# A change to a kernel

A Trainium2 kernel in raw Bass. Each change is traced through the code before it is run; then its result is given, and at the end why.

## The inputs

From the reference program:

~~~python
kernel_name = 'mk_vit_tower_postln_d2_tok_img1024_r4_d6d796'
~~~

The reference program's inputs, by name, type and shape:

~~~text
x: float32 [16, 96, 96, 3]
L0_tok_W_proj: float32 [256, 768]
L0_tok_b_proj: float32 [256]
L0_tok_pos_emb: float32 [36, 256]
L0_attn_Wq: float32 [256, 256]
L0_attn_Wk: float32 [64, 256]
L0_attn_Wv: float32 [64, 256]
L0_attn_W1: float32 [1024, 256]
L0_attn_W2: float32 [256, 1024]
L0_ffn_fast_b: float32 [16, 16]
L0_ffn_w_fc: float32 [1024, 256]
L0_ffn_w_proj: float32 [256, 1024]
L0_ffn_u: float32 [1024, 16]
L0_ffn_v: float32 [16, 256]
L0_ffn_gate: float32 []
L1_attn_Wqkv: float32 [256, 768]
L1_attn_Wout: float32 [256, 256]
L1_ffn_ln_w: float32 [256]
L1_ffn_ln_b: float32 [256]
L1_ffn_router_w: float32 [256, 8]
L1_ffn_gate_w: float32 [8, 256, 512]
L1_ffn_up_w: float32 [8, 256, 512]
L1_ffn_down_w: float32 [8, 512, 256]
L1_ffn_sh_gate: float32 [256, 512]
L1_ffn_sh_up: float32 [256, 512]
L1_ffn_sh_down: float32 [512, 256]
~~~

## The kernel

This version passes the check below. Parts that the changes do not touch are left out, as marked.

~~~python
from contextlib import ExitStack
import numpy as np
import concourse.bass as bass
from concourse import mybir
ALU = mybir.AluOpType
# ... lines 6 to 11 stand in the diff
IMAGES = 16
SEQ = 36
TOK = IMAGES * SEQ
HALF = TOK // 2
PAD = 608
D = 256
DC = D // P
# ... lines 19 to 21 left out
HC = HID // P
HD = 16
KVW = 4 * HD
RANK = 16
TILE = 96
NT = TOK // TILE
TH = NT // 2
EXPERTS = 8
INNER = 512
IC = INNER // P
EW = 2 * DC * INNER + IC * D
SLOT = 128
PART = SLOT // 2
SLOTS = EXPERTS
STEPS = TOK // PART - 1
# ... lines 37 to 42 stand in the diff
for _name, _n in (("ident", P), ("cos", SEQ), ("sin", SEQ), ("odd", 2), ("causal", SEQ), ("iota", EXPERTS),
                  ("steps", STEPS), ("before", EXPERTS * EXPERTS), ("slot", SLOTS), ("tri", TILE), ("ones", P)):
    CONST[_name] = (_at, _n)
    _at += _n
CONSTS = _at
def program(nc, patches, w_patch, patch_bias, pos, qkv0, w1, w2, w_fc, w_proj, u, v, fast_b, gate, qkv1, w_out,
            ln_w, ln_b, ln_w_row, ln_b_row, router, experts, shared, consts, out):
    ctx = ExitStack()
    with ctx:
        def sb(name, shape, dt=F32):
            return ctx.enter_context(nc.sbuf_tensor(name, shape, dt))
        def sem(name):
            return ctx.enter_context(nc.semaphore(name))
        slot_in = nc.dram_tensor("slot_in", (SLOTS * SLOT, D), F32, kind="Internal").ap()
        slot_out = nc.dram_tensor("slot_out", (SLOTS * SLOT, D), F32, kind="Internal").ap()
        def next_place():
            return -(-nc.sbuf_base // 32) * 32
        ex_base = next_place()
        ex = sb("ex", [P, EXPERTS * EW])
        sh = sb("sh", [P, EW])
        def under(e, at, *shape):
            n = int(np.prod(shape))
# ... lines 65 to 71 stand in the diff
        w1_sb = under(6, 0, DC, HID)
        fc_nat = under(6, DC * HID, HC, D)
        def rounded_at(name, base, at, shape):
            return nc.alloc_sbuf_tensor_at(name, [P] + shape, F32R, offset=base + 4 * at)
        fcT = sb("fcT", [P, DC, HID], F32R)
        w2_sb = nc.alloc_sbuf_tensor_at("w2_sb", [P, HC, D], F32, offset=next_place())
        projT = sb("projT", [P, HC, D], F32R)
        x_hi = rounded_at("x_hi", ex_base, 3 * EW, [DC, TOK])
        x_lo = rounded_at("x_lo", ex_base, 3 * EW + DC * TOK, [DC, TOK])
        t4 = rounded_at("t4", ex_base, 3 * EW + 2 * DC * TOK, [TOK])
        r_lo = rounded_at("r_lo", ex_base, 6 * EW, [HC, TOK])
        uT = rounded_at("uT", ex_base, 2 * EW + DC * HID, [HID])
# ... lines 84 to 96 stand in the diff
        tm = sb("tm", [P, NT, D])
        cst = sb("cst", [P, CONSTS])
        small = sb("small", [P, 512])
        _s = [0]
        def sm(n):
            a = _s[0]
            _s[0] += n
            return small[:, a:a + n]
# ... lines 105 to 118 left out
        def const(name):
            a, n = CONST[name]
            return cst[:, a:a + n]
        ident, ones = const("ident"), const("ones")
# ... lines 123 to 129 stand in the diff
        mhalf, rstd2 = sm(NT), sm(TH)
        raws = [xT[:, :, :].rearrange("p a b -> p (a b)"), pT.rearrange("p t q i -> p (t q i)")]
# ... lines 132 to 142 stand in the diff
        shmid = big[:, 0:IC * TOK].rearrange("p (a b) -> p a b", a=IC)
        _b = IC * TOK
# ... lines 145 to 151 stand in the diff
        rank, npart, first = sm(NT), sm(NT), sm(NT)
        cnt, nslot, sstart, send = sm(8), sm(8), sm(8), sm(8)
        eslot = sm(SLOTS)
        posi = sb("posi", [P, NT], I32)
# ... lines 156 to 158 left out
        ps = ctx.enter_context(nc.psum_tensor("ps", [P, 8, 512], F32))
        def bank(i):
            return ps[:, i, :]
        L = {n: sem("in_" + n) for n in (
# ... lines 163 to 171 left out
        raw_out = sem("raw_out")
        swapped = sem("swapped")
# ... lines 174 to 194 stand in the diff
        hi_ready = sem("hi_ready")
        sq_ready = sem("sq_ready")
# ... lines 197 to 217 left out
        tern_out = sem("tern_out")
        u_ready = sem("u_ready")
# ... lines 220 to 225 stand in the diff
        score_t = sem("score_t")
        pos_ready = sem("pos_ready")
# ... lines 228 to 238 left out
        y_back = [sem(f"y_back{t}") for t in range(NT)]
# ... lines 240 to 248 left out
        def shared_bank(t):
            return 4 + t if t < EARLY else 1 + t - EARLY
# ... lines 251 to 262 stand in the diff
        def _(sp):
            for k in range(PC):
                sp.dma_start(pat_sb[:, k, :], patches[k]).then_inc(L[f"patches{k}"], 16)
            for dst, src in ((pbias[:], patch_bias), (pos_sb[:], pos), (u_sb[:], u), (v_sb[:], v), (fb_sb[:], fast_b),
                             (gate_sb[:], gate), (lnw[:], ln_w), (lnb[:], ln_b), (router_sb[:], router)):
                sp.dma_start(dst, src).then_inc(L["small"], 16)
            sp.dma_start(cst[:], consts).then_inc(L["consts"], 16)
            sp.dma_start(qkv0_sb, qkv0).then_inc(L["qkv0"], 16)
            sp.dma_start(proj_nat, w_proj).then_inc(L["proj"], 16)
            sp.dma_start(w2_sb[:], w2).then_inc(L["w2"], 16)
            sp.wait_ge(embedded, 4)
            sp.dma_start(w1_sb, w1).then_inc(L["w1"], 16)
            sp.dma_start(fc_nat, w_fc).then_inc(L["fc"], 16)
            sp.dma_start(qkv1_sb[:], qkv1).then_inc(L["qkv1"], 16)
            sp.dma_start(wo_sb[:], w_out).then_inc(L["wo"], 16)
            sp.dma_start(sh[:], shared).then_inc(L["shared"], 16)
            for e in (0, 1, 2, 6, 7, 3, 4, 5):
# ... lines 280 to 288 stand in the diff
            for s in range(SLOTS):
                sp.dma_start(slot_in[s * SLOT:(s + 1) * SLOT, :], zero).then_inc(slots_zero, 16)
            sp.wait_ge(scattered, 16 * NT)
            for s in range(SLOTS):
                sp.dma_start(slot_x[:, s, :], slot_in[s * SLOT:(s + 1) * SLOT, :]).then_inc(slot_ld[s], 16)
            for s in range(SLOTS):
                sp.wait_ge(y_out, s + 1)
                sp.dma_start(slot_out[s * SLOT:(s + 1) * SLOT, :], yout[:, s % 2, :]).then_inc(y_st[s % 2], 16)
            for H in range(2):
                sp.wait_ge(fin_ready, H + 1)
                sp.dma_start(out[H * HALF:(H + 1) * HALF, :].rearrange("(t p) d -> p t d", p=TILE),
                             fin[0:TILE, TH * H:TH * H + TH, :]).then_inc(s_out_dma, 16)
            sp.wait_ge(s_out_dma, 16 * 2)
        @block.gpsimd
# ... lines 303 to 314 stand in the diff
                    raw, swp = raws[H], swps[H]
                    pool.wait_ge(L["consts"], 16)
                    pool.wait_ge(swapped, n + 1)
                    q = raw[:, 0:2 * HALF]
                    q3 = q.rearrange("p (a t) -> p a t", t=SEQ)
                    nc.gpsimd.tensor_tensor(q3, q3, const("cos").unsqueeze(1).to_broadcast([P, 16, SEQ]),
                                            ALU.mult).then_inc(cos_done, 1)
# ... lines 322 to 325 left out
                    nc.gpsimd.tensor_tensor(qT[:, :, cols(H)], q.rearrange("p (a t) -> p a t", a=2),
                                            swp[:, 0:2 * HALF].rearrange("p (a t) -> p a t", a=2),
                                            ALU.add).then_inc(roped, 1)
                pool.wait_ge(k_roped, 2 * layer + 2)
                pool.wait_ge(roped, 2 * layer + 2)
                nc.gpsimd.memset(soft[:, 1, :, SEQ:64], 0.0).then_inc(vb_zero, 1)
            def rsqrt(n):
                pool.wait_ge(var_ready, n + 1)
                if n:
                    pool.wait_ge(tm_ready, n)
# ... lines 336 to 348 stand in the diff
            for i in range(2 * HC):
                pool.wait_ge(relu_ready, i + 1)
                if i >= 4:
                    pool.wait_ge(mid_ready, 2 * HC + i - 3)
                nc.gpsimd.tensor_tensor(squares[:, i % 4, :], relus[:, i % 4, :], relus[:, i % 4, :],
                                        ALU.mult).then_inc(sq_ready, 1)
            pool.wait_ge(tern_ready, HC + DC)
# ... lines 356 to 363 stand in the diff
            nc.gpsimd.memset(qT[:, :, TOK:PAD], 0.0).then_inc(pads_zero, 1)
            rope(1)
            pool.wait_ge(o_done, 2 * SETS)
            nc.gpsimd.memset(zero, 0.0).then_inc(zero_ready, 1)
# ... lines 368 to 373 left out
            pool.wait_ge(L["rows"], 32)
            pool.wait_ge(tm_ready, 6)
            B6 = [TILE, NT, D]
            nc.gpsimd.tensor_tensor(xe[0:TILE], xn[0:TILE], lnw_row[0:TILE, :].unsqueeze(1).to_broadcast(B6),
                                    ALU.mult).then_inc(xe_sum, 1)
            pool.wait_ge(xe_sum, 1)
            nc.gpsimd.tensor_tensor(xe[0:TILE], xe[0:TILE], lnb_row[0:TILE, :].unsqueeze(1).to_broadcast(B6),
                                    ALU.add).then_inc(xe_sum, 1)
            pool.wait_ge(slots_zero, 16 * SLOTS)
            for t in range(NT):
                pool.wait_ge(pos_ready, 1)
                pool.wait_ge(xe_ready, t + 1)
                pool.indirect_dma_start(slot_in, bass.IndirectOffsetOnAxis(ap=posi[0:TILE, t:t + 1], axis=0),
                                        xe[0:TILE, t, :], None).then_inc(scattered, 16)
# ... lines 388 to 398 left out
        def _(act):
            def rope_in(layer, H):
# ... lines 401 to 404 left out
                for i in range(4):
                    act.wait_ge(qk_done, 4 * n + i + 1)
# ... lines 407 to 456 stand in the diff
                                     scale=0.5).then_inc(up_act, 1)
            def attention(layer):
                rope_in(layer, 0)
                rope_in(layer, 1)
                keys_in(layer, 0)
                if layer == 0:
# ... lines 463 to 482 stand in the diff
                if r < 4:
                    dst = fcT[:, r // 2, (r % 2) * 512:(r % 2) * 512 + 512]
                else:
                    dst = projT[:, 2 * (r - 4):2 * (r - 4) + 2, :].rearrange("p a b -> p (a b)")
                nc.scalar.activation(dst, bank(r % 4), ACT.Copy).then_inc(tern_out, 1)
            def x_high(H):
                for m in range(2):
                    act.wait_ge(fm_done, 2 * H + m + 1)
                    nc.scalar.activation(x_hi[:, m, cols(H)], ps[:, 4 + 2 * H + m, 0:HALF],
                                         ACT.Copy).then_inc(x_hi_ready, 1)
# ... lines 493 to 497 left out
            for r in range(2):
                act.wait_ge(r_done, r + 1)
                nc.scalar.activation(uT[:, r * 512:(r + 1) * 512], bank(r), ACT.Copy).then_inc(r_out, 1)
            for H in range(2):
                act.wait_ge(r_done, 3 + 2 * H)
                nc.scalar.activation(t1[:, cols(H)], ps[0:RANK, 2, 0:HALF], ACT.Copy).then_inc(r_out, 1)
                act.wait_ge(r_done, 4 + 2 * H)
                nc.scalar.activation(t4[:, cols(H)], ps[:, 3, 0:HALF], ACT.Copy).then_inc(t_hi_ready, 1)
                for i in range(HC * H, HC * H + HC):
# ... lines 507 to 509 left out
                    nc.scalar.activation(relus[:, i % 4, :], ps[:, i % 4, 0:HALF], ACT.Relu,
                                         scale=fc_scale[:, i % HC:i % HC + 1]).then_inc(relu_ready, 1)
                    act.wait_ge(relu_ready, i + 1)
                    nc.scalar.activation(r_hi[:, i % HC, cols(H)], relus[:, i % 4, :],
                                         ACT.Square).then_inc(hi_ready, 1)
# ... lines 515 to 520 stand in the diff
                    nc.scalar.activation(score[0:TILE, :], lmax[0:TILE, :], ACT.Tanh, scale=0.5).then_inc(score_t, 1)
                act.wait_ge(up_done, 4 * HC + 2 * i + 1)
                nc.scalar.activation(shmid[:, i % IC, cols(i // IC)], ps[:, 2 * (i % 2), 0:HALF], ACT.Tanh,
                                     scale=0.5).then_inc(sh_act, 1)
            def tokens_out(s):
# ... lines 526 to 528 left out
                nc.scalar.activation(xsT[:, s % 2, :, :], bank(0)[:, 0:2 * SLOT].rearrange("p (c t) -> p c t", c=DC),
                                     ACT.Copy).then_inc(xs_out, 1)
            def gate_tanh(s):
# ... lines 532 to 534 left out
                nc.scalar.activation(mids[:, s % 2, :], bank(1 + 2 * (s % 2)), ACT.Tanh, scale=0.5).then_inc(th_done, 1)
# ... lines 536 to 538 left out
            for s in range(SLOTS):
# ... lines 540 to 542 left out
                nc.scalar.activation(hmT[:, s % 2, :, :], bank(5).rearrange("p (c t) -> p c t", c=IC),
                                     ACT.Copy).then_inc(hmT_out, 1)
# ... lines 545 to 553 left out
        def _(dve):
            chain = [0]
            def link(ins):
                chain[0] += 1
                ins.then_inc(dve_step, 1)
                dve.wait_ge(dve_step, chain[0])
            V = nc.vector
            dve.wait_ge(L["small"], 16 * 9)
            for i in range(4):
                H, m = i // 2, i % 2
                dve.wait_ge(embedded, i + 1)
                V.scalar_tensor_tensor(
                    hT[:, m, cols(H)].rearrange("p (b t) -> p b t", t=SEQ),
                    ps[:, i, 0:HALF].rearrange("p (b t) -> p b t", t=SEQ), pbias[:, m:m + 1],
                    pos_sb[:, m, :].unsqueeze(1).to_broadcast([P, 8, SEQ]), ALU.add, ALU.add).then_inc(h_ready, 1)
            def ternary_scale(nat, half, nhalf, scale, name):
                dve.wait_ge(L[name], 16)
# ... lines 571 to 574 left out
            def ternary(nat, half, nhalf, b, scratch_read):
# ... lines 576 to 580 left out
                V.scalar_tensor_tensor(nat[:, b, :], nat[:, b, :], half[:, b:b + 1], scratch,
                                       ALU.is_gt, ALU.subtract).then_inc(tern_ready, 1)
            def rope_mid(layer, H):
# ... lines 584 to 590 left out
                dve.wait_ge(L["consts"], 16)
                V.tensor_tensor(s4, s4, const("sin").unsqueeze(1).to_broadcast([P, 32, SEQ]),
                                ALU.mult).then_inc(sin_done, 1)
                k = raw[:, 2 * HALF:4 * HALF]
                k3 = k.rearrange("p (a t) -> p a t", t=SEQ)
                link(V.tensor_tensor(k3, k3, const("cos").unsqueeze(1).to_broadcast([P, 16, SEQ]), ALU.mult))
                dve.wait_ge(sin_done, n + 1)
# ... lines 598 to 649 stand in the diff
                    s = 1.0 if scale is None else scale(m)
                    V.scalar_tensor_tensor(xT[:, m, cols(H)], ps[:, model(n, H) + m, 0:HALF], s, hT[:, m, cols(H)],
                                           ALU.mult, ALU.add).then_inc(x_ready, 1)
            def moments(src, n, twice=False):
# ... lines 654 to 661 left out
                V.tensor_scalar(veps[0:TILE, :], mv[0:TILE, 1:2 * TH:2], EPS, None, ALU.add).then_inc(var_ready, 1)
# ... lines 663 to 665 left out
            def norm(n, H):
# ... lines 667 to 669 left out
                def rows(t):
# ... lines 671 to 693 left out
            def t_low(H):
                dve.wait_ge(t_hi_ready, H + 1)
                for g in (1, 3):
                    rows = slice(32 * g, 32 * g + 32)
# ... lines 698 to 747 left out
            def shared_gate(i):
# ... lines 749 to 752 left out
                V.scalar_tensor_tensor(m, m, 0.5, ps[:, 2 * (i % 2) + 1, 0:HALF], ALU.mult,
                                       ALU.mult).then_inc(mid_ready, 1)
            def experts_input(H):
                for m in range(2):
# ... lines 757 to 763 stand in the diff
            norm(2, 1)
            experts_input(1)
            shared_gate(1)
            T8 = [TILE, NT, EXPERTS]
# ... lines 768 to 772 left out
            V.tensor_reduce(lmax[0:TILE, :], t8(lg), AX.X, ALU.max).then_inc(route_s, 1)
# ... lines 774 to 778 left out
            for t in range(NT):
# ... lines 780 to 782 left out
                else:
                    dve.wait_ge(route_s, 1 + t)
                    V.tensor_tensor(ohsum[0:TILE, here], ohsum[0:TILE, (t - 1) * EXPERTS:t * EXPERTS],
                                    ohot[0:TILE, here], ALU.add).then_inc(route_s, 1)
# ... lines 787 to 867 left out
        def _(pe):
            mm, tr = nc.tensor.matmul, nc.tensor.transpose
            for k in range(PC):
                pe.wait_ge(L[f"wp{k}"], 16)
                pe.wait_ge(L[f"patches{k}"], 16)
# ... lines 873 to 878 left out
            def projections(layer, w, stage, between):
                for H in range(2):
                    if H and between:
                        between()
                    pe.wait_ge(h_ready, h_at(stage, H))
                    if H:
                        pe.wait_ge(raw_out, 4 * (2 * layer + 1))
                    for i in range(4):
                        for k in range(DC):
                            last = mm(ps[:, i, 0:HALF], w[:, k, i * P:(i + 1) * P], hT[:, k, cols(H)],
                                      start=(k == 0), stop=(k == DC - 1))
                        last.then_inc(qk_done, 1)
                pe.wait_ge(h_ready, h_at(stage, 1))
# ... lines 892 to 954 stand in the diff
                pe.wait_ge(raw_out, 8 * layer + 8)
                pe.wait_ge(pads_zero, 2 + layer)
                scores(n0)
                for s in range(SETS):
                    if s == 0:
                        pe.wait_ge(roped, 2 * layer + 2)
                    if s == 1:
                        pe.wait_ge(k_ready, 2 * layer + 2)
# ... lines 963 to 974 stand in the diff
                        if m == 0:
                            wait(k)
                        last = mm(ps[:, model(n, H) + m, 0:HALF], w[:, k, m * P:(m + 1) * P], src[:, k, cols(H)],
                                  start=(k == 0), stop=(k == depth - 1))
                    last.then_inc(down_done, 1)
            def token_major(n, H):
                pe.wait_ge(x_ready, 4 * n + 2 * H + 2)
                for t in range(TH):
                    for m in range(2):
                        at = (t % 2) * D + m * P
                        last = tr(ps[0:TILE, model(n, H) + t // 2, at:at + P],
                                  xT[:, m, H * HALF + t * TILE:H * HALF + (t + 1) * TILE], ident)
                last.then_inc(tm_done, 1)
# ... lines 988 to 993 left out
            pe.wait_ge(L["qkv0"], 16)
            pe.wait_ge(L["consts"], 16)
            pe.wait_ge(h_ready, 4)
            def first_up(i):
                H, m = i // HC, i % HC
                if i >= 4:
                    pe.wait_ge(mid_ready, i - 3)
                for k in range(DC):
                    last = mm(ps[:, i % 4, 0:HALF], w1_sb[:, k, m * P:(m + 1) * P], oT[:, k, cols(H)],
                              start=(k == 0), stop=(k == DC - 1))
# ... lines 1004 to 1016 stand in the diff
            down(0, 1, w2_sb, mid, HC, lambda k: pe.wait_ge(mid_ready, HC + k + 1), chunks=(0,))
            token_major(0, 0)
            down(0, 1, w2_sb, mid, HC, lambda k: None, chunks=(1,))
            def transpose_ternary(r):
# ... lines 1021 to 1023 left out
                for j in range(4):
                    if r < 4:
                        k, m = r // 2, 4 * (r % 2) + j
                        src = fc_nat[:, m, k * P:(k + 1) * P]
                    else:
                        k, m = 2 * (r - 4) + j // 2, j % 2
                        src = proj_nat[:, m, k * P:(k + 1) * P]
# ... lines 1031 to 1091 left out
            token_major(1, 1)
            def second_half_back():
                pe.wait_ge(tm_ready, 4)
                back(1, 1, tm)
# ... lines 1096 to 1106 stand in the diff
            back(2, 0, xn)
            def shared_up(i):
# ... lines 1109 to 1123 left out
            pe.wait_ge(L["shared"], 16)
# ... lines 1125 to 1158 left out
            def slot_up(s, part):
# ... lines 1160 to 1168 left out
                for g, at, k in steps:
                    into, begin = bank(1 + 2 * (s % 2) + g), at + k * INNER
# ... lines 1171 to 1216 left out
def constants():
    c = np.zeros((P, CONSTS), np.float32)
    def put(name, a):
        at, n = CONST[name]
# ... lines 1221 to 1237 left out
def kernel(x, L0_tok_W_proj, L0_tok_b_proj, L0_tok_pos_emb, L0_attn_Wq, L0_attn_Wk, L0_attn_Wv, L0_attn_W1,
# ... lines 1239 to 1245 left out
    def heads(w):
        return np.repeat(a(w).reshape(4, HD, D), 4, axis=0).reshape(D, D).T
# ... lines 1248 to 1250 left out
    rows = {
# ... lines 1252 to 1278 left out
    for name, v in rows.items():
        v = np.ascontiguousarray(v)
        arrays["in_" + name] = v
        args.append(nc.dram_tensor("in_" + name, v.shape, mybir.dt.from_np(v.dtype), kind="ExternalInput").ap())
    args.append(nc.dram_tensor("result", (TOK, D), F32, kind="ExternalOutput").ap())
# ... lines 1284 to 1286 left out
~~~

## The check

Each version is built for the chip and then run in the instruction-level simulator with its race detector on. The run must end, and the outputs must be finite and agree with the reference within bounds. A version can fail by a data race, a semaphore race, a deadlock, NaN or inf, wrong values, a read of memory that it has not written, or a refusal by the build. The simulator fills memory that was never written with NaN and refuses most reads of bytes that still belong to an earlier tile.

## Change 1, to the kernel above

~~~diff
--- before.py
+++ after.py
@@ -6,6 +6,7 @@
 ACT = mybir.ActivationFunctionType
 F32 = mybir.dt.float32
 F32R = mybir.dt.float32r
+BF16 = mybir.dt.bfloat16
 I32 = mybir.dt.int32
 AX = mybir.AxisListType
 P = 128
@@ -37,6 +38,8 @@
 assert SLOTS * PART >= TOK - PART
 SETS = 4
 EPS = 1e-5
+VSIZE = 2 * (IMAGES // 2) * 16 * (HD + 1)
+VAT = 2 * EW - VSIZE
 GATE0, UP0, DOWN0 = 0, DC * INNER, 2 * DC * INNER
 CONST = {}
 _at = 0
@@ -65,7 +68,9 @@
             flat = ex[:, e * EW + at:e * EW + at + n]
             return flat.rearrange("p (a b) -> p a b", a=shape[0])
         proj_nat = under(2, 0, DC, HID)
-        k8 = under(3, 0, DC * 8, TOK).rearrange("p (c h) t -> p c h t", c=DC)
+        k2 = under(3, 0, DC * 2, TOK).rearrange("p (c e) t -> p c e t", c=DC)
+        vflat = under(4, VAT, 1, VSIZE).rearrange("p o n -> p (o n)")
+        v17 = vflat.rearrange("p (q r h d) -> p q r h d", q=2, r=IMAGES // 2, h=16)
         pat_sb = under(6, 0, PC, TOK)
         wp_sb = under(6, PC * TOK, PC, D)
         qkv0_sb = under(6, PC * (TOK + D), DC, 2 * D + KVW)
@@ -84,13 +89,16 @@
         qkv1_sb = sb("qkv1_sb", [P, DC, 3 * D])
         wo_sb = sb("wo_sb", [P, DC, D])
         hT = sb("hT", [P, DC, PAD])
-        BIG = DC * PAD + 4 * TOK + 32 * SEQ
+        BIG = HC * TOK
         r_hi = rounded_at("r_hi", next_place(), 0, [HC, TOK])
         big = sb("big", [P, BIG])
         mid = big[:, 0:HC * TOK].rearrange("p (a b) -> p a b", a=HC)
         qT = big[:, 0:DC * PAD].rearrange("p (a b) -> p a b", a=DC)
-        pT = big[:, DC * PAD + 4 * TOK:BIG].rearrange("p (t q i) -> p t q i", t=16, q=2)
-        vbd = sb("vbd", [P, 2, IMAGES // 2, D])
+        mask_bf = nc.alloc_sbuf_tensor_at("mask_bf", [P, P + SEQ], BF16, offset=next_place() + 4 * 3744)
+        late = sb("late", [P, 4096])
+        osb = late[:, 1536:2560].rearrange("p (n r d) -> p n r d", n=2, r=2)
+        pflat = late[:, 2560:2560 + 32 * SEQ + 32]
+        pT = pflat[:, 0:32 * SEQ].rearrange("p (t q i) -> p t q i", t=16, q=2)
         soft = sb("soft", [P, 2, 32, 64])
         oT = sb("oT", [P, DC, TOK])
         xT = sb("xT", [P, DC, TOK])
@@ -123,7 +131,7 @@
         fc_scale, proj_scale = sm(HC), sm(DC)
         fc_half, fc_nhalf, proj_half, proj_nhalf = sm(HC), sm(HC), sm(DC), sm(DC)
         fc_rs = sm(HC)
-        smax, ssum, srec = sm(32), sm(32), sm(32)
+        smax, srec = sm(32), sm(32)
         stats_all, mv_all, veps_all, rstd_all = sm(6 * NT), sm(2 * NT), sm(NT), sm(NT)
         stats, mv, veps, rstd = stats_all[:, 0:6 * TH], mv_all[:, 0:2 * TH], veps_all[:, 0:TH], rstd_all[:, 0:TH]
         veps2 = sm(TH)
@@ -132,11 +140,10 @@
         swps = [tm[:, :, :].rearrange("p a b -> p (a b)")[:, 0:4 * HALF],
                 soft[:, 1, :, :].rearrange("p a b -> p (a b)")[:, 0:4 * HALF]]
         below = soft[:, :, :, :].rearrange("p a b c -> p (a b c)")[:, 0:2048]
-        vflat = vbd[:, :, :, :].rearrange("p a b c -> p (a b c)")
-        xn = vflat[:, 0:NT * D].rearrange("p (a b) -> p a b", a=NT)
-        xe = vflat[:, NT * D:2 * NT * D].rearrange("p (a b) -> p a b", a=NT)
-        lnw_row = vflat[:, 2 * NT * D:2 * NT * D + D]
-        lnb_row = vflat[:, 2 * NT * D + D:2 * NT * D + 2 * D]
+        xn = late[:, 0:NT * D].rearrange("p (a b) -> p a b", a=NT)
+        xe = late[:, NT * D:2 * NT * D].rearrange("p (a b) -> p a b", a=NT)
+        lnw_row = late[:, 2 * NT * D:2 * NT * D + D]
+        lnb_row = late[:, 2 * NT * D + D:2 * NT * D + 2 * D]
         sflat = soft[:, :, :, :].rearrange("p a b c -> p (a b c)")
         slot_x = sflat[:, 0:SLOTS * D].rearrange("p (a b) -> p a b", a=SLOTS)
         xsT = sflat[:, SLOTS * D:SLOTS * D + 2 * DC * SLOT].rearrange("p (n c t) -> p n c t", n=2, c=DC)
@@ -145,7 +152,7 @@
         mids = big[:, _b:_b + 2 * INNER].rearrange("p (n a) -> p n a", n=2)
         hmT = oT[:, :, :].rearrange("p a b -> p (a b)")[:, 0:2 * INNER].rearrange("p (n c t) -> p n c t", n=2, c=IC)
         yout = big[:, _b + 2 * INNER:_b + 2 * INNER + 2 * D].rearrange("p (n d) -> p n d", n=2)
-        zero = vflat[:, 2 * NT * D + 2 * D:2 * NT * D + 3 * D]
+        zero = late[:, 2 * NT * D + 2 * D:2 * NT * D + 3 * D]
         yt, fin = xn, xe
         lg, gt8, ohot, tmp8 = sm(48), sm(48), sm(48), sm(48)
         lmax, eidx, score, posf = sm(NT), sm(NT), sm(NT), sm(NT)
@@ -174,21 +181,17 @@
         cos_done = sem("cos_done")
         sin_done = sem("sin_done")
         roped = sem("roped")
-        k_zero = sem("k_zero")
+        v_again = sem("v_again")
         k_roped = sem("k_roped")
         k_ready = sem("k_ready")
         k_ready2 = sem("k_ready2")
-        v_done = sem("v_done")
-        v_out = sem("v_out")
         s_done = sem("s_done")
-        s_out = sem("s_out")
         s_sub = sem("s_sub")
         s_exp = sem("s_exp")
-        p_ready = sem("p_ready")
-        pt_done = sem("pt_done")
-        pt_out = sem("pt_out")
+        ring_full = sem("ring_full")
+        ring_free = sem("ring_free")
         o_done = sem("o_done")
-        o_out = sem("o_out")
+        o_norm = sem("o_norm")
         up_done = sem("up_done")
         up_act = sem("up_act")
         relu_ready = sem("relu_ready")
@@ -220,6 +223,9 @@
         r_done = sem("r_done")
         r_out = sem("r_out")
         vb_zero = sem("vb_zero")
+        v_ones = sem("v_ones")
+        p_pad = sem("p_pad")
+        mask_ready = sem("mask_ready")
         sh_act = sem("sh_act")
         route_done = sem("route_done")
         route_s = sem("route_s")
@@ -251,12 +257,23 @@
         def cols(H):
             return slice(H * HALF, (H + 1) * HALF)
         block = ctx.enter_context(nc.Block())
-        def key_places(H, groups):
-            k = raws[H][:, 2 * HALF:4 * HALF].rearrange("p (c t) -> p c t", c=DC)
-            for g in groups:
-                rows = slice(32 * g, 32 * g + 32)
-                for hh in range(2):
-                    yield k8[rows, :, 2 * g + hh, cols(H)], k[rows], const("odd")[rows, hh:hh + 1]
+        def keys(H):
+            return raws[H][:, 2 * HALF:4 * HALF].rearrange("p (c t) -> p c t", c=DC)
+        ring = {}
+        for _layer in range(2):
+            _steps = [("v", _layer, 0)] + ([("v", 1, 1)] if _layer else [])
+            for _s in range(SETS):
+                _n = SETS * _layer + _s
+                _steps += [("p", _n, r) for r in range(4)] + ([("o", _n - 1)] if _s else [])
+                if _layer and _s + 2 < SETS:
+                    _steps.append(("v", 1, _s + 2))
+            _steps.append(("o", SETS * _layer + SETS - 1))
+            for _step in _steps:
+                ring[_step] = len(ring)
+        def ring_bank(*step):
+            return 4 + ring[step] % 2
+        def values_at(n):
+            return ring[("v", n // SETS, n % SETS if n >= SETS else 0)] + 1
         def h_at(stage, H):
             return 4 * stage + 2 * H + 2
         @block.sync
@@ -280,9 +297,8 @@
                 if e == 2:
                     sp.wait_ge(down_done, 8)
                 if e == 3:
-                    sp.wait_ge(s_done, 2 * SETS)
+                    sp.wait_ge(o_done, 2 * SETS)
                 sp.dma_start(ex[:, e * EW:(e + 1) * EW], experts[e]).then_inc(in_ex[e], 16)
-            sp.wait_ge(o_done, 2 * SETS)
             sp.dma_start(lnw_row[0:TILE, :], ln_w_row).then_inc(L["rows"], 16)
             sp.dma_start(lnb_row[0:TILE, :], ln_b_row).then_inc(L["rows"], 16)
             sp.wait_ge(zero_ready, 1)
@@ -303,12 +319,20 @@
         def _(pool):
             nc.gpsimd.memset(hT[:, :, TOK:PAD], 0.0).then_inc(pads_zero, 1)
             nc.gpsimd.memset(qT[:, :, TOK:PAD], 0.0).then_inc(pads_zero, 1)
-            for g in range(4):
-                nc.gpsimd.memset(k8[:, :, 2 * g:2 * g + 2, :], 0.0).then_inc(k_zero, 1)
-            nc.gpsimd.memset(vbd[:, :, :, :], 0.0).then_inc(vb_zero, 1)
+            nc.gpsimd.memset(vflat, 0.0).then_inc(vb_zero, 1)
             nc.gpsimd.memset(soft[:, 0, :, SEQ:64], 0.0).then_inc(vb_zero, 1)
             nc.gpsimd.memset(mhalf, -0.5).then_inc(consts_set, 1)
+            nc.gpsimd.memset(pflat[:, 32 * SEQ:], 1.0).then_inc(p_pad, 1)
             pool.wait_ge(consts_set, 1)
+            pool.wait_ge(vb_zero, 2)
+            pool.wait_ge(p_pad, 1)
+            for hh in range(2):
+                nc.gpsimd.memset(v17[64 * hh:64 * hh + 64, :, :, hh:16:2, HD:HD + 1].rearrange(
+                    "p q r h d -> p (q r) h d"), 1.0).then_inc(v_ones, 1)
+                pool.wait_ge(v_ones, hh + 1)
+            pool.wait_ge(L["consts"], 16)
+            nc.gpsimd.tensor_copy(mask_bf[:, 0:P], ident).then_inc(mask_ready, 1)
+            nc.gpsimd.tensor_copy(mask_bf[:, P:P + SEQ], const("causal")).then_inc(mask_ready, 1)
             def rope(layer):
                 for H in range(2):
                     n = 2 * layer + H
@@ -336,13 +360,12 @@
                 nc.gpsimd.tensor_tensor(rstd[0:TILE, :], veps[0:TILE, :], mhalf[0:TILE, 0:TH],
                                         ALU.pow).then_inc(rstd_ready, 1)
             rope(0)
-            pool.wait_ge(s_done, SETS)
+            pool.wait_ge(o_done, SETS)
             nc.gpsimd.memset(fb4[:, :, :], 0.0).then_inc(fb_zero, 1)
             pool.wait_ge(fb_zero, 1)
             pool.wait_ge(L["small"], 16 * 9)
             nc.gpsimd.tensor_copy(fb4[:, :, 0:RANK],
                                   fb_sb[:, :].unsqueeze(1).to_broadcast([RANK, 4, RANK])).then_inc(fb_ready, 1)
-            pool.wait_ge(s_done, SETS)
             nc.gpsimd.memset(u4, 0.0).then_inc(u_zero, 1)
             for n in range(2):
                 rsqrt(n)
@@ -356,8 +379,11 @@
             nc.gpsimd.memset(soft[:, 0, :, SEQ:64], 0.0).then_inc(vb_zero, 1)
             pool.wait_ge(up_done, 4 * HC)
             pool.wait_ge(mid_ready, 4 * HC)
-            nc.gpsimd.memset(under(3, 0, 1, (2 * DC + 1) * TOK), 0.0).then_inc(k_zero, 1)
-            nc.gpsimd.memset(under(4, 0, 1, (HC + 1) * 4 * 32 + 4 * HALF), 0.0).then_inc(k_zero, 1)
+            nc.gpsimd.memset(vflat[:, 0:512], 0.0).then_inc(v_again, 1)
+            pool.wait_ge(v_again, 1)
+            for hh in range(2):
+                nc.gpsimd.memset(v17[64 * hh:64 * hh + 64, 0, 0:2, hh:16:2, HD:HD + 1], 1.0).then_inc(v_ones, 1)
+                pool.wait_ge(v_ones, hh + 3)
             for n in range(2, 4):
                 rsqrt(n)
             pool.wait_ge(down_done, 8)
@@ -407,50 +433,49 @@
                     nc.scalar.activation(raw[:, i * HALF:(i + 1) * HALF], ps[:, i, 0:HALF], ACT.Copy,
                                          scale=0.25 if i < 2 else 1.0).then_inc(raw_out, 1)
             def v_in_grouped():
-                act.wait_ge(vb_zero, 1)
-                act.wait_ge(v_done, 1)
+                act.wait_ge(v_ones, 2)
+                act.wait_ge(ring_full, ring[("v", 0, 0)] + 1)
                 for q in range(2):
                     for hh in range(2):
-                        src = ps[64 * q:64 * q + SEQ, 4, :].rearrange("p (a c) -> p a c", c=HD)
-                        dst = vbd[64 * hh:64 * hh + SEQ, q, :, :].rearrange("p r (k b c) -> p (r k) b c", k=4, b=2)
-                        nc.scalar.activation(dst[:, :, :, HD * hh:HD * hh + HD],
-                                             src.unsqueeze(2).to_broadcast([SEQ, 32, 2, HD]),
-                                             ACT.Copy).then_inc(v_out, 1)
+                        src = ps[64 * q:64 * q + SEQ, ring_bank("v", 0, 0), :].rearrange("p (a c) -> p a c", c=HD)
+                        dst = v17[64 * hh:64 * hh + SEQ, q, :, :, 0:HD].rearrange(
+                            "p r (k b e) d -> p (r k) b e d", k=4, b=2)
+                        last = nc.scalar.activation(dst[:, :, :, hh, :],
+                                                    src.unsqueeze(2).to_broadcast([SEQ, 32, 2, HD]), ACT.Copy)
+                last.then_inc(ring_free, 1)
             def v_in(s):
-                act.wait_ge(v_done, s + 2)
+                if s == 0:
+                    act.wait_ge(v_ones, 4)
+                act.wait_ge(ring_full, ring[("v", 1, s)] + 1)
                 for q in range(2):
                     for hh in range(2):
-                        src = ps[64 * q:64 * q + SEQ, 7, :].rearrange("p (r b c) -> p r b c", r=2, b=8)
-                        dst = vbd[64 * hh:64 * hh + SEQ, q, 2 * s:2 * s + 2, :].rearrange("p r (b c) -> p r b c", b=8)
-                        last = nc.scalar.activation(dst[:, :, :, HD * hh:HD * hh + HD],
-                                                    src[:, :, :, HD * hh:HD * hh + HD], ACT.Copy)
-                last.then_inc(v_out, 1)
+                        src = ps[64 * q:64 * q + SEQ, ring_bank("v", 1, s), :].rearrange(
+                            "p (r b c) -> p r b c", r=2, b=8)
+                        dst = v17[64 * hh:64 * hh + SEQ, q, 2 * s:2 * s + 2, hh:16:2, 0:HD]
+                        last = nc.scalar.activation(dst, src[:, :, :, HD * hh:HD * hh + HD], ACT.Copy)
+                last.then_inc(ring_free, 1)
             def softmax_exp(n):
                 for h in range(2):
                     act.wait_ge(s_sub, 2 * n + h + 1)
                     x = soft[:, n % 2, 16 * h:16 * h + 16, 0:SEQ]
                     nc.scalar.activation(x, x, ACT.Exp).then_inc(s_exp, 1)
-            def attn_out(n, last):
+            def weights_in(n):
                 for r in range(4):
-                    act.wait_ge(pt_done, 4 * n + r + 1)
+                    act.wait_ge(ring_full, ring[("p", n, r)] + 1)
                     if r == 0 and n:
                         act.wait_ge(o_done, n)
-                    src = ps[:, 4 + r % 2, :].rearrange("p (t q i) -> p t q i", t=4, q=2)[:, :, :, 0:SEQ]
-                    nc.scalar.activation(pT[:, 4 * r:4 * r + 4, :, :], src, ACT.Copy).then_inc(pt_out, 1)
-                if not last:
-                    softmax_exp(n + 1)
-                act.wait_ge(o_done, n + 1)
+                    src = bank(ring_bank("p", n, r)).rearrange("p (t q i) -> p t q i", t=4, q=2)[:, :, :, 0:SEQ]
+                    nc.scalar.activation(pT[:, 4 * r:4 * r + 4, :, :], src, ACT.Copy).then_inc(ring_free, 1)
+            def heads_out(n):
                 s = n % SETS
-                nc.scalar.activation(oT[:, :, s * 4 * SEQ:(s + 1) * 4 * SEQ],
-                                     ps[:, 6, 0:8 * SEQ].rearrange("p (c t) -> p c t", c=DC),
-                                     ACT.Copy).then_inc(o_out, 1)
+                act.wait_ge(ring_full, ring[("o", n)] + 1)
+                nc.scalar.activation(oT[:, :, s * 4 * SEQ:(s + 1) * 4 * SEQ].rearrange("p c (b i) -> p c b i", i=SEQ),
+                                     bank(ring_bank("o", n)).rearrange("p (c b i) -> p c b i", c=DC, b=4)[:, :, :, 0:SEQ],
+                                     ACT.Copy).then_inc(ring_free, 1)
             def keys_in(layer, H):
                 act.wait_ge(k_roped, 2 * layer + H + 1)
-                if H == 0:
-                    act.wait_ge(k_zero, 4 + 2 * layer)
-                for dst, src, mask in key_places(H, range(2, 4)):
-                    last = nc.scalar.activation(dst, src, ACT.Copy, scale=mask)
-                last.then_inc(k_ready2, 1)
+                nc.scalar.activation(k2[:, :, 1, cols(H)], keys(H), ACT.Copy,
+                                     scale=const("odd")[:, 1:2]).then_inc(k_ready2, 1)
             def first_tanh(i):
                 act.wait_ge(up_done, i + 1)
                 nc.scalar.activation(mid[:, i % HC, cols(i // HC)], ps[:, i % 4, 0:HALF], ACT.Tanh,
@@ -463,20 +488,28 @@
                     v_in_grouped()
                 else:
                     v_in(0)
+                    v_in(1)
+                n0 = SETS * layer
                 keys_in(layer, 1)
-                n0 = SETS * layer
                 softmax_exp(n0)
                 for s in range(SETS):
-                    if layer and s < SETS - 1:
-                        v_in(s + 1)
                     if layer == 0 and s == SETS - 1:
                         for i in range(4):
                             first_tanh(i)
-                    attn_out(n0 + s, s == SETS - 1)
+                    weights_in(n0 + s)
+                    if s:
+                        heads_out(n0 + s - 1)
+                    if s < SETS - 1:
+                        softmax_exp(n0 + s + 1)
+                    if layer and s + 2 < SETS:
+                        v_in(s + 2)
             for k in range(PC):
                 act.dma_start(wp_sb[:, k, :], w_patch[:, k, :]).then_inc(L[f"wp{k}"], 16)
             attention(0)
-            for i in range(4, 2 * HC):
+            for i in range(4, HC):
+                first_tanh(i)
+            heads_out(SETS - 1)
+            for i in range(HC, 2 * HC):
                 first_tanh(i)
             def ternary_out(r):
                 act.wait_ge(tern_done, r + 1)
@@ -515,6 +548,7 @@
                     if i == 2:
                         x_high(1)
             attention(1)
+            heads_out(2 * SETS - 1)
             for i in range(2 * IC):
                 if i == 3:
                     act.wait_ge(route_s, 1)
@@ -598,52 +632,44 @@
                 V.tensor_tensor(k, k, swp[:, 2 * HALF:4 * HALF], ALU.add).then_inc(k_roped, 1)
                 dve.wait_ge(k_roped, n + 1)
             def rope_k(layer, H):
-                if H == 0:
-                    dve.wait_ge(k_zero, 4 + 2 * layer)
-                for dst, src, mask in key_places(H, range(0, 2)):
-                    last = V.tensor_scalar(dst, src, mask, None, ALU.mult)
-                last.then_inc(k_ready, 1)
-            def scores_in(n):
+                V.tensor_scalar(k2[:, :, 0, cols(H)], keys(H), const("odd")[:, 0:1], None,
+                                ALU.mult).then_inc(k_ready, 1)
+            def scores_max(n):
                 dve.wait_ge(s_done, n + 1)
+                link(V.tensor_reduce(smax.rearrange("p (g h) -> p g h", g=4),
+                                     ps[:, 0:4, 0:8 * SEQ].rearrange("p g (h j) -> p g h j", j=SEQ), AX.X, ALU.max))
                 if n >= 2:
-                    dve.wait_ge(pt_done, 4 * (n - 1))
+                    dve.wait_ge(ring_full, ring[("p", n - 2, 3)] + 1)
                 if n % SETS < 2:
                     dve.wait_ge(vb_zero, 2 + 2 * (n // SETS) + n % SETS)
-                src = ps[:, 0:4, 0:8 * SEQ].rearrange("p g (s j) -> p g s j", j=SEQ)
-                dst = soft[:, n % 2, :, 0:SEQ].rearrange("p (g s) j -> p g s j", g=4)
-                mask = const("causal").unsqueeze(1).unsqueeze(1).to_broadcast([P, 4, 8, SEQ])
-                V.tensor_tensor(dst, src, mask, ALU.add).then_inc(s_out, 1)
-            def scores_max(n):
-                x = soft[:, n % 2, :, 0:SEQ]
-                dve.wait_ge(s_out, n + 1)
-                link(V.tensor_reduce(smax, x, AX.X, ALU.max))
                 for h in range(2):
                     part = slice(16 * h, 16 * h + 16)
-                    V.tensor_tensor(x[:, part, :], x[:, part, :],
-                                    smax[:, part].unsqueeze(2).to_broadcast([P, 16, SEQ]),
-                                    ALU.subtract).then_inc(s_sub, 1)
+                    V.tensor_tensor(soft[:, n % 2, part, 0:SEQ].rearrange("p (g h) j -> p g h j", g=2),
+                                    ps[:, 2 * h:2 * h + 2, 0:8 * SEQ].rearrange("p g (h j) -> p g h j", j=SEQ),
+                                    smax[:, part].rearrange("p (g h) -> p g h", g=2).unsqueeze(3).to_broadcast(
+                                        [P, 2, 8, SEQ]), ALU.subtract).then_inc(s_sub, 1)
             def scores_norm(n):
-                x = soft[:, n % 2, :, 0:SEQ]
-                for h in range(2):
-                    part = slice(16 * h, 16 * h + 16)
-                    dve.wait_ge(s_exp, 2 * n + h + 1)
-                    last = V.tensor_reduce(ssum[:, part], x[:, part, :], AX.X, ALU.add)
-                link(last)
-                link(V.reciprocal(srec, ssum))
-                V.tensor_tensor(x, x, srec.unsqueeze(2).to_broadcast([P, 32, SEQ]), ALU.mult).then_inc(p_ready, 1)
+                o17 = ps[:, 6:8, 0:16 * (HD + 1)].rearrange("p r (h d) -> p r h d", d=HD + 1)
+                dve.wait_ge(o_done, n + 1)
+                link(V.reciprocal(srec.rearrange("p (r h) -> p r h", r=2).unsqueeze(3), o17[:, :, :, HD:HD + 1]))
+                if n >= 2:
+                    dve.wait_ge(ring_full, ring[("o", n - 2)] + 1)
+                V.tensor_tensor(osb[:, n % 2, :, :].rearrange("p r (h d) -> p r h d", d=HD), o17[:, :, :, 0:HD],
+                                srec.rearrange("p (r h) -> p r h", r=2).unsqueeze(3).to_broadcast([P, 2, 16, HD]),
+                                ALU.mult).then_inc(o_norm, 1)
             def attention(layer):
                 rope_mid(layer, 0)
                 rope_k(layer, 0)
                 rope_mid(layer, 1)
                 rope_k(layer, 1)
                 n0 = SETS * layer
-                scores_in(n0)
                 scores_max(n0)
                 for s in range(SETS):
+                    if s < SETS - 1:
+                        scores_max(n0 + s + 1)
+                    elif layer:
+                        residual(2, 0)
                     scores_norm(n0 + s)
-                    if s < SETS - 1:
-                        scores_in(n0 + s + 1)
-                        scores_max(n0 + s + 1)
             def residual(n, H, scale=None):
                 for m in range(2):
                     dve.wait_ge(down_done, 4 * n + 2 * H + m + 1)
@@ -757,7 +783,6 @@
                     dve.wait_ge(fm_done, 8 + 2 * H + m + 1)
                     V.tensor_scalar(hT[:, m, cols(H)], ps[:, normed(2, H) + m, 0:HALF], lnw[:, m:m + 1],
                                     lnb[:, m:m + 1], ALU.mult, ALU.add).then_inc(h_ready, 1)
-            residual(2, 0)
             norm(2, 0)
             residual(2, 1)
             experts_input(0)
@@ -892,63 +917,83 @@
                 if layer == 0:
                     for b in range(IMAGES):
                         for k in range(DC):
-                            last = mm(ps[64 * (b % 2):64 * (b % 2) + SEQ, 4, (b // 2) * KVW:(b // 2 + 1) * KVW],
+                            last = mm(ps[64 * (b % 2):64 * (b % 2) + SEQ, ring_bank("v", 0, 0), (b // 2) * KVW:(b // 2 + 1) * KVW],
                                       hT[:, k, SEQ * b:SEQ * b + SEQ], w[:, k, 2 * D:2 * D + KVW],
                                       start=(k == 0), stop=(k == DC - 1))
-                    last.then_inc(v_done, 1)
+                    last.then_inc(ring_full, 1)
+            def ring_place(*step):
+                if ring[step] >= 2:
+                    pe.wait_ge(ring_free, ring[step] - 1)
+                return ring_bank(*step)
             def set_values(s):
-                if s:
-                    pe.wait_ge(v_out, 4 + s)
+                into = ring_place("v", 1, s)
                 for r in range(2):
                     for q in range(2):
                         b = 4 * s + 2 * r + q
                         for k in range(DC):
-                            last = mm(ps[64 * q:64 * q + SEQ, 7, r * D:(r + 1) * D],
+                            last = mm(ps[64 * q:64 * q + SEQ, into, r * D:(r + 1) * D],
                                       hT[:, k, SEQ * b:SEQ * b + SEQ], qkv1_sb[:, k, 2 * D:3 * D],
                                       start=(k == 0), stop=(k == DC - 1))
-                last.then_inc(v_done, 1)
+                last.then_inc(ring_full, 1)
             def scores(n):
                 s = n % SETS
                 if n % SETS:
-                    pe.wait_ge(s_out, n)
+                    pe.wait_ge(s_sub, 2 * n)
+                for g in range(4):
+                    mm(ps[:, g, 0:8 * SEQ], mask_bf[:, 0:P],
+                       mask_bf[:, P:P + SEQ].unsqueeze(1).to_broadcast([P, 8, SEQ]), start=True, stop=False)
                 for r in range(2):
                     for c in range(DC):
                         for q in range(2):
                             b = 4 * s + 2 * r + q
-                            last = mm(ps[64 * q:64 * q + 64, 2 * r + c, 0:8 * SEQ], qT[:, c, SEQ * b:SEQ * b + 64],
-                                      k8[:, c, :, SEQ * b:SEQ * b + SEQ], start=True, stop=True)
+                            at = (2 * r + c) * 2 * SEQ
+                            for g in range(4):
+                                rows = slice(32 * g, 32 * g + 32)
+                                last = mm(ps[64 * q:64 * q + 64, g, at:at + 2 * SEQ],
+                                          qT[rows, c, SEQ * b:SEQ * b + 64], k2[rows, c, :, SEQ * b:SEQ * b + SEQ],
+                                          start=False, stop=(r == 1 and c == 1))
                 last.then_inc(s_done, 1)
-            def values(n, layer):
-                s = n % SETS
-                pe.wait_ge(p_ready, n + 1)
+            def weights(n):
                 for r in range(4):
-                    if 4 * n + r >= 2:
-                        pe.wait_ge(pt_out, 4 * n + r - 1)
+                    into = bank(ring_place("p", n, r))
+                    pe.wait_ge(s_exp, 2 * n + 1 + r // 2)
                     for j in range(4):
                         t = 4 * r + j
-                        last = tr(ps[:, 4 + r % 2, j * P:(j + 1) * P],
+                        last = tr(into[:, j * P:(j + 1) * P],
                                   soft[:, n % 2, 2 * t:2 * t + 2, :].rearrange("p a b -> p (a b)"), ident)
-                    last.then_inc(pt_done, 1)
-                if n == 2 * SETS - 1:
-                    token_major(2, 0)
-                pe.wait_ge(pt_out, 4 * n + 4)
+                    last.then_inc(ring_full, 1)
+            def values(n):
+                s = n % SETS
+                pe.wait_ge(ring_free, max(ring[("p", n, 3)] + 1, values_at(n)))
+                pe.wait_ge(p_pad, 1)
                 if n:
-                    pe.wait_ge(o_out, n)
+                    pe.wait_ge(o_norm, n)
                 for r in range(2):
-                    for q in range(2):
-                        for c in range(DC):
-                            for g in range(4):
-                                t = 4 * (2 * r + c) + g
-                                at = c * 4 * SEQ + (2 * r + q) * SEQ
-                                last = mm(ps[32 * g:32 * g + 32, 6, at:at + SEQ],
-                                          vbd[:, q, 2 * s + r, (4 * c + g) * 32:(4 * c + g) * 32 + 32],
-                                          pT[:, t, q, :], start=True, stop=True)
+                    for c in range(DC):
+                        for g in range(4):
+                            t = 4 * g + 2 * r + c
+                            h = 8 * c + 2 * g
+                            for q in range(2):
+                                at = (2 * t + q) * SEQ
+                                last = mm(ps[64 * q:64 * q + 64, 6 + r, h * (HD + 1):(h + 2) * (HD + 1)],
+                                          pflat[:, at:at + 64], v17[:, q, 2 * s + r, h:h + 2, :],
+                                          start=True, stop=True)
                 last.then_inc(o_done, 1)
-            def attention(layer, w, stage, between=None, before_last=None):
+            def heads(n):
+                pe.wait_ge(o_norm, n + 1)
+                into = bank(ring_place("o", n))
+                for r in range(2):
+                    for c in range(DC):
+                        at = c * 2 * P + r * P
+                        last = tr(into[:, at:at + P], osb[:, n % 2, r, c * P:(c + 1) * P], ident)
+                last.then_inc(ring_full, 1)
+            def attention(layer, w, stage, between=None, before_last=None, in_last=None):
                 projections(layer, w, stage, between)
                 n0 = SETS * layer
                 if layer:
                     set_values(0)
+                    set_values(1)
+                pe.wait_ge(mask_ready, 2)
                 pe.wait_ge(roped, 2 * layer + 1)
                 pe.wait_ge(k_ready, 2 * layer + 1)
                 pe.wait_ge(k_ready2, 2 * layer + 1)
@@ -963,12 +1008,16 @@
                         pe.wait_ge(k_ready2, 2 * layer + 2)
                     if s < SETS - 1:
                         scores(n0 + s + 1)
-                        if layer:
-                            set_values(s + 1)
-                    pe.wait_ge(v_out, 4 + s + 1 if layer else 4)
                     if s == SETS - 1 and before_last:
                         before_last()
-                    values(n0 + s, layer)
+                    weights(n0 + s)
+                    if s:
+                        heads(n0 + s - 1)
+                    if s == SETS - 1 and in_last:
+                        in_last()
+                    values(n0 + s)
+                    if layer and s + 2 < SETS:
+                        set_values(s + 2)
             def down(n, H, w, src, depth, wait, chunks=(0, 1)):
                 for m in chunks:
                     for k in range(depth):
@@ -1004,13 +1053,16 @@
                 last.then_inc(up_done, 1)
             def first_chunks():
                 pe.wait_ge(L["w1"], 16)
-                pe.wait_ge(o_out, 2)
-                pe.wait_ge(s_out, 4)
+                pe.wait_ge(ring_free, ring[("o", 1)] + 1)
+                pe.wait_ge(s_sub, 2 * SETS)
                 for i in range(4):
                     first_up(i)
             attention(0, qkv0_sb, 0, before_last=first_chunks)
-            pe.wait_ge(o_out, 4)
-            for i in range(4, 2 * HC):
+            for i in range(4, HC):
+                first_up(i)
+            heads(SETS - 1)
+            pe.wait_ge(ring_free, ring[("o", SETS - 1)] + 1)
+            for i in range(HC, 2 * HC):
                 first_up(i)
             pe.wait_ge(L["w2"], 16)
             down(0, 0, w2_sb, mid, HC, lambda k: pe.wait_ge(mid_ready, k + 1))
@@ -1096,11 +1148,12 @@
             pe.wait_ge(L["qkv1"], 16)
             def first_half_out():
                 pe.wait_ge(L["wo"], 16)
-                pe.wait_ge(o_out, 6)
-                pe.wait_ge(s_out, 8)
+                pe.wait_ge(ring_free, ring[("o", SETS + 1)] + 1)
+                pe.wait_ge(s_sub, 4 * SETS)
                 down(2, 0, wo_sb, oT, DC, lambda k: None)
-            attention(1, qkv1_sb, 2, second_half_back, first_half_out)
-            pe.wait_ge(o_out, 8)
+            attention(1, qkv1_sb, 2, second_half_back, first_half_out, lambda: token_major(2, 0))
+            heads(2 * SETS - 1)
+            pe.wait_ge(ring_free, ring[("o", 2 * SETS - 1)] + 1)
             down(2, 1, wo_sb, oT, DC, lambda k: None)
             token_major(2, 1)
             pe.wait_ge(xn_ready, 1)
~~~

### Trace

1. Hunks in order.
   - BF16 name; VSIZE and VAT.
   - `k8` becomes `k2`, and `vflat`/`v17` move into `ex`.
   - BIG shrinks; `late`, `osb`, `pflat` and `mask_bf` are new; `vbd` and `ssum` go; xn, xe, rows and `zero` move to `late`.
   - Semaphores are replaced by ring_full/ring_free, o_norm, v_ones, p_pad, mask_ready and v_again.
   - The `ring` table drives banks 4 and 5.
   - SP waits o_done before e==3.
   - Pool: new memsets and mask copies; u4/fb4 now wait on o_done; a partial second clear of `vflat`.
   - ACT: v_in, weights_in, heads_out, keys_in.
   - DVE: scores_max from PSUM, scores_norm on banks 6 and 7, residual(2, 0) earlier.
   - PE: mask matmul, row-tiled scores, unnormalised values, heads, ring waits.

2. Space and overlaps. HC=8, so BIG = 4608, which equals mid and r_hi (8*576). It was 2*608+2304+1152 = 4672, so `big` shrinks; `late` is as large as `vbd` (4096). In `late`: osb 1536..2560, pT 2560..3712, pad to 3744, mask_bf 164 bf16 = 82 words, 3744..3826. `zero` is 3584..3840 and overlaps mask_bf, but its memset follows `pool.wait_ge(o_done, 2 * SETS)`, after every scores call. The row DMAs (3072..3584) follow the same wait on SP, because e==3 comes before them in its order. xe is written after tm_ready 6, which needs down(2, 1), issued after heads(7) and its ring_free wait. Closed.

3. `v17`: VSIZE = 2*8*16*17 = 4352 and EW = 3072, so VAT = 1792 and it ends at 6*EW, where r_lo begins. The removed second clear covered slot 4 words 0..2304, so FFN scratch reaches 512 words into v17. The new code clears `vflat[:, 0:512]` under the same up_done and mid_ready waits, then rewrites ones for q=0, r 0 and 1 (2*272 = 544 covers 512). u4 and fb4 writes now wait o_done 4, after the last layer 0 values read. ACT v_in(0) waits v_ones 4. Closed.

4. `k2` has no zero fill. Is every byte written? It is [P,2,2,576]; DVE writes e=0 and ACT e=1 over both halves, masked by odd, so it is dense. The layer 1 writes come after k_roped, hence after raw_out and qk_done, which PE signals after the FFN matmuls that read x_hi and x_lo in those bytes.

5. Score layout. Bank g, column (2r+c)*72 + 36e + j, head 8c+2g+e. soft index is 8g+4r+2c+e, so pair t = 4g+2r+c, exactly what values uses, with h = 8c+2g. Transposed partitions are 64e+j and v17 holds parity hh at 64hh. Columns match. Half h of soft holds banks 2h and 2h+1; weights r waits s_exp 2n+1+r//2, correct for t=4r..4r+3.

6. Accumulation. The mask matmul has start=True over 128 partitions and 288 columns of each bank; the following ones have start=False. By the Trainium skill's PSUM page, a matmul without first_mm adds where the bit is set, so each column block becomes mask plus q·k. Do different row tiles share a bank? Row tile g always writes bank g, so no. The mask operands are both bf16 and written by Pool before mask_ready 2.

7. Over-reads. scores reads 64 columns of qT. Set 1 reaches 252+64 = 316, past 288, but PE waits roped 2*layer+2 before scores(n0+1). b=15 reaches 604 of 608, zeroed. values reads pflat at+64: last at = 31*36 = 1116, end 1180, within 1184; the pad is set to 1.0 and p_pad waited. Junk query rows 36..63 thus have denominators from real exp sums (at least 1) or 64, so reciprocal stays finite and the heads transpose meets no NaN. Soft key pads 36..63 are zero, so the ones in v17 rows 36..63 add nothing.

8. Ring order. Layer 0: v 0; p0 1..4; p1 5..8; o0 9; p2 10..13; o1 14; p3 15..18; o2 19; o3 20. PE emits weights, heads(s-1), values; ACT emits weights_in, heads_out(s-1): same order. Layer 1: v0 21, v1 22, p4 23..26, v2 27, p5 28..31, o4 32, v3 33, and so on; ACT v_in(s+2) follows heads_out, and PE set_values(s+2) follows heads. Step k waits ring_free k-1, meaning step k-2 consumed. Each step increments once, both v_in variants on their last activation only.

9. Bank 5 at set_values(0) in layer 1: is the FFN use drained? ring_free 20 is old by then, but PE first waits h_ready for the stage's second half and tm_ready 4, so DVE has read the norm results. The norm readers and exact banks are in left-out lines; nothing printed shows another reader pending. Values banks 6 and 7 come later still.

10. PSUM 6/7 reuse: values(n) waits o_norm n, after the osb multiply. osb is double buffered and DVE waits ring_full of o(n-2). srec and smax are produced through `link`, which answers the skill's warning that same-engine read-after-write needs a semaphore. Patterns have three free dims at most, and one PSUM tensor input each.

11. pT and raws[1] share bytes. weights_in(0) writes after s_exp, which follows s_sub, which follows DVE's rope_k(1) in its FIFO; PE waited roped for both halves before weights(0). keys_in(layer, 1) is earlier on ACT. soft[:, 1], also swps[1], is written at n=1 after vb_zero 3 and at n=5 after vb_zero 5, both issued after roped. Ordered.

12. Deadlock, layer 0 end: PE before_last waits ring_free 15 (heads_out(1), ACT s=2) and s_sub 8 (DVE s=2). ACT first_tanh(0..3) then weights_in(3). first_up(4..7) waits mid_ready 1..4; DVE passes scores_norm(3) once values(3), already issued, is done. heads(3) and heads_out(3) both sit before i=8. Layer 1 end: DVE iteration 3 runs residual(2, 0) waiting down_done from before_last; token_major(2, 0) waits x_ready 10, then values(7), then scores_norm(7). heads(6) needs o_norm 7, given before the residual. No cycle. The residual overwrites xT, raws[0], whose readers finished before PE passed roped, k_ready and k_ready2.

13. heads_out: column c*256 + r*128 + 64q + i gives b = 2r+q, placed at s*144 + 36b + i, matching image 4s+2r+q. v_in_grouped: 4k+2b+e maps kv head k to four heads. Values agree.

14. No fault is found in printed lines. The riskiest new access is the write of banks 4 and 5 by early set_values, closed by `pe.wait_ge(h_ready, h_at(stage, 1))`; next is the 64-wide pflat read, closed by the p_pad memset. The forecast is a pass, with residual risk in left-out lines.

Verdict before the run: it passes the check (chance of passing: 80 in 100).

### Result

The version passed the check. It also gave the right result on a Trainium2 chip.

## Why change 1 passed

A near version failed with a data race:

~~~text
RaceCondition: Serialization hazard (Pool instruction with Q7 core 4 writing SBUF partitions 64-79 then Pool instruction with Q7 core 0 writing SBUF partitions 64-79): the earlier instruction is Pool instruction #10 and engine Pool is only synchronized with Pool instructions through #9 when the current instruction issues; two Q7 cores both reading, or both writing, the same 16 SBUF partitions at the same time can corrupt data and hang the Pool engine (seen on trn2 hardware). Make the Pool engine wait for the earlier instruction's completion before it issues the current one.
Earlier instruction:
[cut]
~~~

From that version to this one:

~~~diff
--- before.py
+++ after.py
@@ -325,8 +325,10 @@
             nc.gpsimd.memset(pflat[:, 32 * SEQ:], 1.0).then_inc(p_pad, 1)
             pool.wait_ge(consts_set, 1)
-            pool.wait_ge(vb_zero, 1)
+            pool.wait_ge(vb_zero, 2)
+            pool.wait_ge(p_pad, 1)
             for hh in range(2):
                 nc.gpsimd.memset(v17[64 * hh:64 * hh + 64, :, :, hh:16:2, HD:HD + 1].rearrange(
                     "p q r h d -> p (q r) h d"), 1.0).then_inc(v_ones, 1)
+                pool.wait_ge(v_ones, hh + 1)
             pool.wait_ge(L["consts"], 16)
             nc.gpsimd.tensor_copy(mask_bf[:, 0:P], ident).then_inc(mask_ready, 1)
@@ -382,4 +384,5 @@
             for hh in range(2):
                 nc.gpsimd.memset(v17[64 * hh:64 * hh + 64, 0, 0:2, hh:16:2, HD:HD + 1], 1.0).then_inc(v_ones, 1)
+                pool.wait_ge(v_ones, hh + 3)
             for n in range(2, 4):
                 rsqrt(n)
~~~

The place that could most easily have broken is the new Pool code that writes ones into `v17`. The `hh = 1` memset starts at partition 64, so its core 0 writes partitions 64-79. In a full-height Pool instruction that starts at partition 0, core 4 serves those partitions.

The near version waited only for `consts_set` 1 and `vb_zero` 1 before the loop. Its message has core 4 write 64-79, then core 0, with Pool synchronized only through #9. The earlier instruction is likely the `pflat` pad memset, the last full-height one, issued just after the `mhalf` memset that `consts_set` covers. The `hh = 0` memset stops at partition 63 and cannot be it. `pool.wait_ge(p_pad, 1)` closes that pair, though the two memsets write different bytes.

`pool.wait_ge(v_ones, hh + 1)` also finishes the `hh = 1` memset before the full-height `mask_bf` copies, where the cores meet in the opposite order. `pool.wait_ge(v_ones, hh + 3)` does the same before `rsqrt`, whose 96 partitions include 64-79. Removal of these two waits alone was not run.

The deciding rule comes from the message: two Q7 cores must not both read or both write the same 16 partitions at once. The Trainium skill's GPSIMD page adds that consecutive Pool instructions are no barrier between cores.

The trace in hindsight. No step decided the case on this hazard. Step 3 closed the `v17` writes by bytes and consumers, without asking which Q7 core serves partition 64. Step 7 used `p_pad` only for PE's read, while the same semaphore's wait on Pool is what the near version lacked.

Step 6 is incomplete at "Row tile g always writes bank g, so no": that holds for the score matmuls, but the mask matmul contracts over all 128 rows and writes each of banks 0 to 3.

The recounted sizes, ring indices and semaphore values hold. Step 9 rested on left-out norm readers; the pass raises no fault there in the simulator, and the chip run gave right values.

To carry over. When a change adds Pool compute instructions that start at a partition other than 0, recount the Q7 cores from that start and check for a completion wait against neighbouring Pool instructions on the same 16 partitions, even when their bytes differ.
